# A change to a kernel

A Trainium2 kernel in Tile. Each change is traced through the code before it is run; then its result is given, and at the end why.

## The inputs

From the reference program:

~~~python
kernel_name = 'mk_perceiver_d4_seqx_r4_16a352'
~~~

The reference program's inputs, by name, type and shape:

~~~text
x: float32 [2, 64, 256]
ctx_768: float32 [2, 1024, 192]
mask_BxS2_bk0: bool [2, 1024]
L0_xattn_ln_x_g: float32 [192]
L0_xattn_ln_x_b: float32 [192]
L0_xattn_ln_l_g: float32 [256]
L0_xattn_ln_l_b: float32 [256]
L0_xattn_qn_g: float32 [64]
L0_xattn_kn_g: float32 [64]
L0_xattn_Wq: float32 [256, 256]
L0_xattn_Wkv: float32 [512, 192]
L0_xattn_Wlkv: float32 [512, 256]
L0_xattn_Wo: float32 [256, 256]
L0_xattn_bo: float32 [256]
L0_attn_Wq: float32 [256, 512]
L0_attn_Wkv: float32 [256, 128]
L0_attn_Wo: float32 [512, 256]
L0_attn_norm_w: float32 [256]
L0_attn_norm_b: float32 [256]
L0_attn_out_norm_w: float32 [256]
L0_attn_out_norm_b: float32 [256]
L0_ffn_router_w: float32 [8, 256]
L0_ffn_w1: float32 [8, 256, 512]
L0_ffn_w2: float32 [8, 512, 256]
L1_xattn_Wq: float32 [256, 256]
L1_xattn_bq: float32 [256]
L1_xattn_Wk: float32 [192, 256]
L1_xattn_bk: float32 [256]
L1_xattn_Wv: float32 [192, 256]
L1_xattn_bv: float32 [256]
L1_xattn_Wo: float32 [256, 256]
L1_xattn_bo: float32 [256]
L1_attn_W: float32 [32, 256]
L1_attn_b: float32 [32]
L1_ffn_gate_w: float32 [256, 8]
L1_ffn_w1: float32 [8, 256, 1024]
L1_ffn_b1: float32 [8, 1024]
L1_ffn_w2: float32 [8, 1024, 256]
L1_ffn_b2: float32 [8, 256]
L2_xattn_w_q: float32 [256, 1024]
L2_xattn_w_k: float32 [192, 1024]
L2_xattn_w_v: float32 [192, 1024]
L2_xattn_w_o: float32 [1024, 256]
L2_xattn_b_o: float32 [256]
L2_attn_qkv_w: float32 [256, 768]
L2_attn_qkv_b: float32 [768]
L2_attn_qn_scale: float32 [16]
L2_attn_qn_bias: float32 [16]
L2_attn_kn_scale: float32 [16]
L2_attn_kn_bias: float32 [16]
L2_attn_ttt_gate: float32 [256, 1024]
L2_attn_ttt_val: float32 [256, 1024]
L2_attn_ttt_proj: float32 [1024, 256]
L2_attn_proj_w: float32 [256, 256]
L2_attn_proj_b: float32 [256]
L2_ffn_router_w: float32 [8, 256]
L2_ffn_w_gate: float32 [8, 512, 256]
L2_ffn_w_up: float32 [8, 512, 256]
L2_ffn_w_down: float32 [8, 256, 512]
L3_xattn_Wq: float32 [256, 256]
L3_xattn_bq: float32 [256]
L3_xattn_Wk: float32 [192, 256]
L3_xattn_bk: float32 [256]
L3_xattn_Wv: float32 [192, 256]
L3_xattn_bv: float32 [256]
L3_xattn_W1: float32 [256, 512]
L3_xattn_b1: float32 [512]
L3_xattn_W2: float32 [512, 256]
L3_xattn_b2: float32 [256]
L3_attn_Wz: float32 [256, 256]
L3_attn_bz: float32 [256]
L3_attn_Wh: float32 [256, 256]
L3_attn_bh: float32 [256]
L3_ffn_Wg: float32 [256, 8]
L3_ffn_bg: float32 [8]
L3_ffn_W0: float32 [8, 256, 1024]
L3_ffn_b0: float32 [8, 1024]
L3_ffn_W1: float32 [8, 256, 1024]
L3_ffn_b1: float32 [8, 1024]
L3_ffn_W2: float32 [8, 1024, 256]
L3_ffn_b2: float32 [8, 256]
~~~

## The kernel

This version passes the check below. Parts that the changes do not touch are left out, as marked.

~~~python
from contextlib import ExitStack, contextmanager
import concourse.bass as bass
import concourse.tile as tile
from concourse import mybir
from concourse.masks import make_identity
from concourse._compat import with_exitstack
F32 = mybir.dt.float32
U8 = mybir.dt.uint8
BF16 = mybir.dt.bfloat16
U32 = mybir.dt.uint32
AF = mybir.ActivationFunctionType
ALU = mybir.AluOpType
AX = mybir.AxisListType
PSUM = bass.MemoryType.PSUM
ET = mybir.EngineType
P = 128
D = 256
NB = 2
# ... lines 19 to 37 left out
    at, places = 0, {}
# ... lines 39 to 43 left out
COL, N_COL = _places(_COL)
SMALL, N_SMALL = _places(_SMALL)
@with_exitstack
def tile_perceiver(ctx: ExitStack, tc: tile.TileContext, i: dict, out: bass.AP):
    nc = tc.nc
    const = ctx.enter_context(tc.tile_pool(name="const", bufs=1))
    xpool = ctx.enter_context(tc.tile_pool(name="x", bufs=2))
    tok = ctx.enter_context(tc.tile_pool(name="tok", bufs=2))
    small = ctx.enter_context(tc.tile_pool(name="small", bufs=4))
    wpool = ctx.enter_context(tc.tile_pool(name="w", bufs=1))
    def stage_pool(**given):
        return tc.tile_pool(reuse_waits="tile", **given)
# ... lines 56 to 67 left out
    def bank():
        return psum_now["b"].tile([P, 512], F32, tag="b", name="bank")
    def two_banks():
        return psum_now["a"].tile([P, 1024], F32, tag="a", name="two_banks")
    def stat(n=1, name="stat"):
        return small.tile([P, n], F32, tag=f"s{n}", bufs=12 if n == 1 else 4, name=name)
    turn = [0]
    def evacuate(dst, src, on_vector=False):
# ... lines 76 to 92 left out
    W_BUFS = {"w8": 6, "w4": 4, "w2": 6}
    def weight(name, index=None):
        src = i[name] if index is None else i[name][index]
# ... lines 96 to 108 left out
    ctxA = const.tile([P, NB, 2, 512], F32, name="ctxA")
    ctxB = const.tile([P, NB, 512], F32, name="ctxB")
    l1f_b2 = const.tile([8, D], F32, name="l1f_b2")
    l3f_b2 = const.tile([8, D], F32, name="l3f_b2")
    nc.scalar.dma_start(cols, i["cols"])
    nc.scalar.dma_start(ctx_gb, i["ctx_gb"])
    def row(name):
        at, n = ROW[name]
        return rows[:, at : at + n]
    def col(name, k=0):
        at, _ = COL[name]
        return cols[:, at + k : at + k + 1]
    def router(name, c):
        at, n = SMALL[name]
        return routers[:, c, at : at + n]
    ident = const.tile([P, P], F32, name="ident")
# ... lines 125 to 129 left out
    ones = const.tile([P, P], F32, name="ones")
# ... lines 131 to 135 left out
        channel_multiplier=1,
# ... lines 137 to 139 left out
        channel_multiplier=-1,
# ... lines 141 to 149 left out
    place = const.tile([P, 1], F32, name="place")
    nc.gpsimd.iota(
        place, pattern=[[0, 1]], base=0, channel_multiplier=1,
        allow_small_or_imprecise_dtypes=True,
# ... lines 154 to 157 left out
        bit = bits[:, k : k + 1]
# ... lines 159 to 168 left out
    iota8 = const.tile([P, 8], F32, name="iota8")
    nc.gpsimd.iota(
        iota8, pattern=[[1, 8]], base=0, channel_multiplier=0,
        allow_small_or_imprecise_dtypes=True,
# ... lines 173 to 175 left out
        nc.scalar.activation(junk, behind, func, scale=0.0)
    def rstd_of(var, n=1, then=None, bias=eps, scale=1.0):
        root, r = stat(n, "root"), stat(n, "rstd")
        nc.scalar.activation(root, var, AF.Sqrt, bias=bias, scale=scale)
        if then is not None:
            table_for(then, root[:, 0:1])
        nc.vector.reciprocal(r, root)
        return r
    def layernorm(src, name="xl", tag="xl", twice=False, then=None):
        st = stat(6, "bn_st")
        nc.vector.bn_stats(st, src)
        mv = stat(2, "bn_mv")
# ... lines 188 to 196 left out
        return transposed(xl, 2, on_vector=True)
    def transposed(src, n, pool=tok, tag="xT", name="xT", on_vector=False):
        t = pool.tile([P, n, P], F32, tag=tag, name=name)
        for at in range(0, n, 4):
# ... lines 201 to 210 left out
    def accumulate(dst, pairs):
        for k, (lhsT, rhs) in enumerate(pairs):
            nc.tensor.matmul(dst, lhsT, rhs, start=(k == 0), stop=(k == len(pairs) - 1))
    def residual(x, ps, bias=None):
        base = x
        if bias is not None:
            base = tok.tile([P, D], F32, tag="xb", name="x_bias")
            nc.gpsimd.tensor_tensor(base, x, bias, ALU.add)
        new = xpool.tile([P, D], F32, tag="x", name="x_new")
        nc.vector.tensor_tensor(new, ps, base, ALU.add)
        return new
    @contextmanager
    def in_written_order(behind=None):
        traced = nc.cur_bb.bb.instructions
        first = len(traced)
        last = {}
        for ins in reversed(traced):
            if ins.engine == ET.PE:
                last[ET.PE] = ins
                break
        yield last
        def put_behind(ins, other):
            tc.add_manual_dep(
                ins, other.name,
                mybir.DependencyInfo(
                    mybir.DependencyClass.NoSync, mybir.DependencyReason.DATA
                ),
                reason="in_written_order",
            )
        for ins in nc.cur_bb.bb.instructions[first:]:
            if ins.engine in (ET.PE, ET.DVE, ET.Activation, ET.Pool):
                if ins.engine in last:
                    put_behind(ins, last[ins.engine])
                elif behind and ins.engine == ET.PE:
                    for other in behind.values():
                        if other.engine != ET.Pool:
                            put_behind(ins, other)
                last[ins.engine] = ins
    def keep_busy(n, ps=None):
        if ps is None:
            ps = bank()
        for _ in range(n):
            nc.tensor.matmul(ps[:, :D], ones, ctxA[:, 0, 0, :D], start=True, stop=True)
    waiting = []
    def later(work=None):
        if waiting:
            waiting.pop()()
        if work is not None:
            waiting.append(work)
    def gate(xT, name, bias=None):
        ps = bank()
        accumulate(ps[:, :8], [(xT[:, c, :], router(name, c)) for c in range(2)])
        lg = stat(8, "logits")
# ... lines 264 to 267 left out
        best = stat(8, "best")
        nc.vector.max(best, lg)
        diff, th, w = stat(name="g_d"), stat(name="g_t"), stat(2, "top_w")
        nc.vector.tensor_tensor(diff, best[:, 0:1], best[:, 1:2], ALU.subtract)
        nc.scalar.activation(th, diff, AF.Tanh, scale=0.5)
        at = small.tile([P, 8], U32, tag="at", name="at")
        nc.vector.max_index(at, best, lg)
        atf = stat(8, "atf")
# ... lines 276 to 278 left out
        comb, second = stat(8, "comb"), stat(8, "second")
# ... lines 280 to 284 left out
        ps = bank()
        nc.tensor.transpose(ps[0:8, :P], comb, ident)
        cT = tok.tile([8, P], F32, tag="cT", name="cT")
        nc.vector.tensor_copy(cT, ps[0:8, :P])
        ps = bank()
# ... lines 290 to 292 left out
        def __init__(self, x, comb):
            self.x, self.comb = x, comb
# ... lines 295 to 302 left out
    def features(xT, w, at, n):
        ps = bank()
        for f in range(n):
            accumulate(
                ps[:, f * P : (f + 1) * P],
                [(w[:, c, (at + f) * P : (at + f + 1) * P], xT[:, c, :]) for c in range(2)],
            )
        return ps
    half = [slice(64 * n, 64 * n + 64) for n in range(2)]
    def context_values(ps, w, b, t, us=(0, 1)):
# ... lines 313 to 322 left out
        def __init__(self, v_pool, bk):
            self.kT = {}
            self.v = v_pool.tile([P, NB, 2, 4, D], F32, name="n_v")
            self.bk = bk
        def room(self, pool, pieces):
            for c, b in pieces:
                self.kT[c, b] = pool.tile([P, 2, 512], F32, name=f"n_kT{c}{b}")
# ... lines 330 to 404 left out
    def steps(work, n=9):
        for _, _ in zip(range(n), work):
            pass
    PAIRS, OVER = 4, 4
# ... lines 409 to 446 left out
        def less_sums_of(self, name):
            at = SMALL[name][0] - SMALL["l1f"][0]
            return self.less_sums[:, at : at + 8]
    class Shelf:
        def __init__(self, name, order, place, more=None, over="more"):
            self.name, self.order, self.place, self.more = name, order, place, more
            self.over = over
            self.at = {}
        def room(self, tag, n):
            if tag == "more":
                return self.more.tile([P, n], F32, name="more_w")
            return wpool.tile([P, n], F32, tag=tag, bufs=W_BUFS[tag], name=f"{self.name}_w_sb")
        def keep(self, key, t, wide):
            self.at[key] = lambda c, f: t[:, c * wide + f.start : c * wide + f.stop]
        def load(self, r):
            for n in self.order:
                src = i[f"{self.name}_w{n}"]
                _, _, chunks, wide = src.shape
                for j in range(2):
                    t = self.room(self.place(r, n), chunks * wide)
                    nc.sync.dma_start(t, src[r + PAIRS * j].rearrange("p c f -> p (c f)"))
                    self.keep((r, j, n), t, wide)
        def fetch(self, j, n, index, pool):
            src = i[f"{self.name}_w{n}"]
            _, _, chunks, wide = src.shape
            if pool is None:
                t = self.room(self.over, chunks * wide)
            else:
                t = pool.tile([P, chunks * wide], F32, name=f"m_w{n}")
            nc.gpsimd.indirect_dma_start(
                t, None, src.rearrange("e p c f -> (e p) (c f)"),
                bass.IndirectOffsetOnAxis(ap=index[:, j : j + 1], axis=0),
                bounds_check=8 * P - 1, oob_is_err=False,
            )
            self.keep((OVER, j, n), t, wide)
    def quarter_tile(j):
        return slice(j * 32, j * 32 + 32), j
    class Level:
        def __init__(self, name, act, width, gated, least, biases=None, b2=None, bias=None):
            self.name, self.act, self.width, self.gated = name, act, width, gated
            self.least, self.step = least, 64 - least
            self.biases, self.b2, self.bias = biases, b2, bias
        def room_for_sums(self):
            low, high = slice(0, 512), slice(512, 1024)
            ps = two_banks()
            if self.width == 512:
                return [[(ps[:, low], 1, low, 0), (ps[:, high], 1, high, 1)]]
            if not self.gated:
                return [[(ps[:, low], 1, low, 0), (ps[:, high], 1, high, 1)]]
            other = two_banks()
            return [
                [(ps[:, low], 1, low, 0), (ps[:, high], 0, low, 2)],
                [(other[:, low], 1, high, 1), (other[:, high], 0, high, 3)],
            ]
        def tiles_of(self, equal):
            if equal:
                return [(slice(j * 64, j * 64 + 64), j) for j in range(2)]
            if self.least == 0:
                return [(slice(0, P), 1)]
            return [(quarter_tile(j)[0], min(j, 1)) for j in range(4)]
    def experts(level, x, shelf, pool, over_pool, fill):
        count, width, name = consts.count, level.width, level.name
        turns = width // 512
        from_slot = pool.tile([P, OVER + 1, P], F32, name="from_slot")
        pick = pool.tile([P, PAIRS, P], F32, name="m_pick")
        slot_w = pool.tile([P, PAIRS, P], F32, name="slot_w")
        cT = tok.tile([8, P], F32, tag="cT", name="cT")
        acc = bank()[:, :D]
        xg, hT, y, own, prods, split = {}, {}, {}, {}, {}, {}
# ... lines 516 to 534 left out
        def gates(r, half, h):
            if r not in prods:
                prods[r] = pool.tile([P, width], F32, name="m_prod", bufs=2)
            if not level.gated:
                for k, (part, _, _, _) in enumerate(half):
                    nc.scalar.activation(prods[r][:, k * 512 : k * 512 + 512], part, level.act)
                return
            g = pool.tile([P, 512], F32, name="m_g", bufs=2)
            nc.scalar.activation(g, half[0][0], level.act)
            nc.vector.tensor_tensor(
                prods[r][:, h * 512 : h * 512 + 512], half[1][0], g, ALU.mult
            )
        def gather(r, chosen=None):
            ps = bank()
            for c in range(2):
                nc.tensor.matmul(
                    ps[:, c * P : (c + 1) * P], xl[:, c * P : (c + 1) * P],
                    pick[:, r] if chosen is None else chosen, start=True, stop=True,
                )
            xg[r] = pool.tile([P, 2, P], F32, name="m_xg", bufs=2)
            nc.scalar.copy(xg[r].rearrange("p c s -> p (c s)"), ps[:, : 2 * P])
        def turn(r, k):
            if k == 0:
                hT[r] = pool.tile([P, width // P, P], F32, name="m_hT", bufs=2)
            ps = bank()
            for f in range(4):
                nc.tensor.transpose(
                    ps[:, f * P : (f + 1) * P],
                    prods[r][:, (4 * k + f) * P : (4 * k + f + 1) * P], ident,
                )
            dst = hT[r][:, 4 * k : 4 * k + 4].rearrange("p f s -> p (f s)")
            if k or turns == 1:
                nc.vector.tensor_copy(dst, ps)
            else:
                nc.scalar.copy(dst, ps)
# ... lines 570 to 577 left out
        def take_y(r, ps):
            y[r] = pool.tile([P, D], F32, name="m_y", bufs=2)
            nc.scalar.copy(y[r], ps[:, :D])
# ... lines 581 to 583 left out
        def scatter(r):
            nc.tensor.matmul(
                acc, from_slot[:, r], y[r], start=(r == 0 and level.b2 is None),
                stop=(r >= PAIRS - 1), skip_group_check=True,
            )
        def read_split(r):
            split[r] = nc.values_load(
                split_at[0:1, r : r + 1], engines=[ET.PE], min_val=0, max_val=1,
                skip_runtime_bounds_check_because="a comparison wrote it",
            )
# ... lines 594 to 600 left out
        with in_written_order() as done:
# ... lines 602 to 604 left out
            xT = tok.tile([P, 2, P], F32, tag="xT", name="xT")
# ... lines 606 to 611 left out
            xl = tok.tile([P, D], F32, tag="xl", name="xl")
# ... lines 613 to 615 left out
            lg, best = stat(8, "logits"), stat(8, "best")
# ... lines 617 to 624 left out
            at = small.tile([P, 8], U32, tag="at", name="at")
            nc.vector.max_index(at, best, lg)
            atf = stat(8, "atf")
            nc.vector.tensor_copy(atf, at)
            first, second, mask = (pool.tile([P, 8], F32, name=f"m_m{k}") for k in range(3))
# ... lines 630 to 633 left out
            away = pool.tile([P, 8], F32, name="m_away")
            nc.vector.tensor_scalar(away, mask, 1024.0, -1024.0, ALU.mult, ALU.add)
            diff, th, w = stat(name="g_d"), stat(name="g_t"), stat(2, "top_w")
# ... lines 637 to 644 left out
            pos, number, limit = (
                pool.tile([P, 8], F32, name=n) for n in ("m_pos", "m_number", "m_limit")
            )
            equal = pool.tile([P, PAIRS], F32, name="m_equal")
            split_at = small.tile([P, PAIRS], U32, tag="split", name="split")
# ... lines 650 to 659 left out
            def picked(r):
                nc.vector.tensor_scalar(
                    pick[:, r], count, pos[:, PAIRS + r : PAIRS + r + 1], None, ALU.is_equal
                )
                nc.vector.scalar_tensor_tensor(
                    pick[:, r, :64], count[:, :64], pos[:, r : r + 1], pick[:, r, :64],
                    ALU.is_equal, ALU.add,
                )
# ... lines 668 to 693 left out
            comb = stat(8, "comb")
# ... lines 695 to 708 left out
            more = pool.tile([P, 8], F32, name="m_more")
# ... lines 710 to 714 left out
            sums = level.room_for_sums()
        def ways_back():
            ps = bank()
            for k in range(PAIRS):
                nc.tensor.transpose(ps[:, k * P : (k + 1) * P], slot_w[:, k], ident)
            nc.scalar.copy(from_slot[:, :PAIRS].rearrange("p r s -> p (r s)"), ps)
            if level.b2 is not None:
                ps = bank()
                nc.tensor.transpose(ps[0:8, :P], comb, ident)
                nc.scalar.copy(cT, ps[0:8, :P])
        def open_sums(r):
            sums = level.room_for_sums()
# ... lines 727 to 730 left out
        def over_features():
# ... lines 732 to 752 left out
            place = stat(2, "place_over")
# ... lines 754 to 757 left out
            over, over_w, one_w = (
                pool.tile([P, P], F32, name=n) for n in ("over", "over_w", "one_w")
# ... lines 760 to 773 left out
            sums = level.room_for_sums()
# ... lines 775 to 789 left out
        def over_outputs(index):
            for k in range(turns):
                turn(OVER, k)
            po = bank()
# ... lines 794 to 798 left out
        seen = done
        for h, half in enumerate(sums):
            by_tiles(0, seen, lambda tiles: hidden(0, half, tiles))
            with in_written_order() as seen:
# ... lines 803 to 805 left out
                if half is sums[-1]:
# ... lines 807 to 812 left out
                    sums = open_sums(1)
        for r in range(1, PAIRS):
            for h, half in enumerate(sums):
                by_tiles(r, seen, lambda tiles: hidden(r, half, tiles))
                with in_written_order() as seen:
# ... lines 818 to 820 left out
                    if h == len(sums) - 1:
                        if r + 1 < PAIRS:
                            gather(r + 1)
                        po = bank()
            by_tiles(r - 1, seen, lambda tiles: out_of(r - 1, po, tiles))
            with in_written_order() as seen:
# ... lines 827 to 829 left out
                if r + 1 < PAIRS:
                    sums = open_sums(r + 1)
                if r == PAIRS - 1:
                    some = nc.values_load(
                        any_over[0:1, 0:1],
                        engines=[ET.PE, ET.Activation, ET.DVE, ET.Pool],
                        min_val=0, max_val=1,
                        skip_runtime_bounds_check_because="a comparison wrote it",
                    )
                else:
                    scatter(r - 1)
        with tc.If(some == 0) as none:
            pass
        with none.Else():
            with in_written_order(seen):
                index = over_features()
        with in_written_order(seen) as seen:
            scatter(PAIRS - 2)
            fill(4)
            po = bank()
        by_tiles(PAIRS - 1, seen, lambda tiles: out_of(PAIRS - 1, po, tiles))
        with in_written_order() as seen:
            take_y(PAIRS - 1, po)
            fill(5)
            scatter(PAIRS - 1)
        with tc.If(some == 0) as none:
            pass
        with none.Else():
# ... lines 858 to 863 stand in the diff
        name="l0x_prep", bufs=2
    ) as prep, in_written_order():
        xh = pool.tile([P, NB, 2, 4, CD + 1], F32, name="xh")
        cx_dram = i["ctx"].rearrange("p (b n t) d -> p b n t d", b=NB, n=2)
        wv = pool.tile([CH + 1, 2, D], F32, name="l0x_wv")
        m8 = pool.tile([P, NB, NK], U8, name="m8")
        wk = weight("l0x_wk")
        wlkv = weight("l0x_wlkv")
        wq = weight("l0x_wq")
        for b in range(NB):
            nc.sync.dma_start(ctxA[:, b], i["ctxA"][:, b])
# ... lines 875 to 880 left out
        nc.sync.dma_start(m8, i["mask"].partition_broadcast(P))
# ... lines 882 to 887 left out
        nc.sync.dma_start(l3f_b2, i["l3f_b2"])
# ... lines 889 to 907 left out
        parts = list(enumerate((slice(0, P), half[0])))
        LAT = 4
        groups = [(b, t) for b in range(NB) for t in (0, 2)]
        mv, rstd, kq, rn = {}, {}, {}, {}
# ... lines 912 to 931 left out
        def statistics(g):
            b, t = groups[g]
            mv[g] = small.tile([P, 4, 2], F32, tag="cx_mv", name="cx_mv")
            for k in range(4):
                st = stat(6, "bn_st")
# ... lines 937 to 965 left out
        def sums(g):
# ... lines 967 to 1037 left out
        def softmax(k):
            main, extra = sc[k]
            b, _ = k
# ... lines 1041 to 1064 left out
        def weigh(k):
            b, _ = k
            po = bank()
# ... lines 1068 to 1100 left out
        ps = bank()
# ... lines 1102 to 1185 left out
        ps = bank()
# ... lines 1187 to 1189 left out
    kv1.room(ahead1.enter_context(stage_pool(name="l1x_k", bufs=1)), pieces)
    fill = [kv1.keys(0, 0), kv1.keys(0, 1), kv1.keys(1, 0), kv1.values(1, 2)]
    steps(fill[0], 3)
    with psum(2, 4), stage_pool(name="l0a", bufs=1) as pool, in_written_order():
        wq, wkv, wo = weight("l0a_wq"), weight("l0a_wkv"), weight("l0a_wo")
        xl = layernorm(x, twice=True, then=AF.Exp)
        xlT = pool.tile([P, 2, P], F32, name="l0a_xT")
        base = tok.tile([P, D], F32, tag="xb", name="x_bias")
        nc.gpsimd.tensor_tensor(base, x, row("l0a_ob"), ALU.add)
        steps(fill[1], 2)
        ps = bank()
# ... lines 1201 to 1206 left out
        ps = features(xlT, wkv, 0, 1)
# ... lines 1208 to 1219 left out
        ps = bank()
# ... lines 1221 to 1281 left out
        ps = bank()
# ... lines 1283 to 1288 left out
        st, mv = stat(6, "bn_st"), stat(2, "bn_mv")
# ... lines 1290 to 1302 left out
    with psum(2, 4), stage_pool(name="l0f", bufs=2) as pool:
# ... lines 1304 to 1329 left out
        at = COL[bq][0]
# ... lines 1331 to 1385 left out
        def turn(u, k, busy=0):
            t = u % 4
            pT[u, k] = att.tile(
                [P, 4, P], F32, tag=f"pT{t}{k}", bufs=1 if 2 * k + 1 <= t else 2,
                name="pT",
            )
            ps = bank()
            keep_busy(busy, ps)
            turn_into(ps, u, k)
            return ps
# ... lines 1396 to 1411 left out
            wide = att.tile([P, 4, 32], F32, tag="wide", bufs=2, name="wide")
# ... lines 1413 to 1423 left out
        def weigh(g, k, wide=None):
# ... lines 1425 to 1436 left out
        def heads_of(g, weighed=None):
# ... lines 1438 to 1495 left out
        ahead.enter_context(stage_pool(name="l3x_v", bufs=1, side="right")), "l3x_bk"
    )
    kv3.wv = weight("l3x_wv")
    fill = [kv3.values_of(0, 0), kv3.values_of(0, 1), kv3.values(0, 2), kv3.values(1, 0)]
    with psum(3, 2), stage_pool(name="l1x", bufs=1) as pool, stage_pool(
        name="l1x_att", bufs=3
    ) as att:
# ... lines 1503 to 1506 left out
        ps = bank()
# ... lines 1508 to 1510 left out
    consts = Counting(ctx.enter_context(stage_pool(name="counting", bufs=1)))
# ... lines 1512 to 1515 left out
    shelf = Shelf(
        "l1f", (1, 2), lambda r, n: "more" if (r, n) in ((1, 2), (2, 1)) else "w8",
        bias_scope.enter_context(stage_pool(name="l1f_more", bufs=4)),
    )
# ... lines 1520 to 1752 left out
    ) as nsp:
# ... lines 1754 to 1836 left out
        def opened(w, inT, more=(), ps=None, feats=range(8)):
            if ps is None:
                ps = two_banks()
            for f in feats:
                terms = [(w[:, c, f * P : (f + 1) * P], inT[:, c, :]) for c in range(2)]
                terms += [(chunk(rows_, f), e) for rows_, e in more]
                for k, (lhsT, rhs) in enumerate(terms):
                    nc.tensor.matmul(
                        chunk(ps, f), lhsT, rhs, start=(f % 4 == 0 and k == 0), stop=False,
                        skip_group_check=True,
                    )
            return ps
        def closed(ps, rows_, e):
            for f in range(8):
                nc.tensor.matmul(
                    chunk(ps, f), chunk(rows_, f), e, start=False, stop=True,
                    skip_group_check=True,
# ... lines 1854 to 1868 left out
        parts = [slice(0, 512), slice(512, 1024)]
        def hidden(a, bps, sig, s, hT, then=None, olds=None):
# ... lines 1871 to 1896 left out
        class Chain:
            def __init__(self, name, gram, m, part):
                self.name, self.m = name, m
                self.n = nsp.tile([P, P], F32, tag=f"{name}_n", bufs=1, name="ns_n0")
                nc.scalar.copy(self.n, gram)
                junk = nsp.tile([P, P], F32, tag="j", bufs=1, name="ns_junk")
                nc.vector.scalar_tensor_tensor(
                    junk, gram, 1.0, m, ALU.mult, ALU.mult, accum_out=part
                )
# ... lines 1906 to 1964 left out
        for step in range(STEPS):
            sig, s, hT = act("sig", "sig"), act("s", "s"), act(f"hT{step}", f"hT{step}")
# ... lines 1967 to 2058 left out
        hT = act("h", "h")
        hidden(a, bps, act("sg1", "sig"), act("s", "s"), hT)
        ps = bank()
        for k, old in enumerate(past):
            over_features(chunk(ps, k), old["hT"], hT)
# ... lines 2064 to 2066 left out
        for c in range(2):
            accumulate(
                chunk(ps, c),
                [(w_proj[:, f, c * P : (c + 1) * P], chunk(hT, f)) for f in range(8)]
                + [(chunk(old["y"], c), chunk(cross, k)) for k, old in enumerate(past)],
            )
        oT = pool.tile([P, D], F32, tag="dp0", name="l2t_oT")
        nc.scalar.copy(oT, ps[:, :D])
        ps = bank()
        accumulate(ps[:, :D], [(chunk(oT, c), w_out[:, c, :]) for c in range(2)])
        x = residual(x, ps[:, :D], row("l2t_pb"))
    kv3.room(ahead.enter_context(stage_pool(name="l3x_k2", bufs=1)), [(0, 1), (1, 1)])
    more_scope = ExitStack()
    shelf = Shelf(
        "l2f", (1, 2), lambda r, n: "w8" if n == 1 else "w4" if r < 1 else "more",
        more_scope.enter_context(stage_pool(name="l2f_more", bufs=5)),
    )
# ... lines 2084 to 2091 stand in the diff
            steps(last, (0, 2, 1, 1, 0, 0)[k])
            steps(rest, (0, 0, 0, 0, 2, 2)[k])
            keep_busy((1, 0, 1, 1, 0, 0)[k])
        x = experts(Level("l2f", AF.Silu, 512, True, 32), x, shelf, pool, pool, fill_l2f)
    more_scope.close()
    with psum(3, 2), stage_pool(name="l3x", bufs=1) as pool, stage_pool(
        name="l3x_att", bufs=3
    ) as att:
        wq, w1, w2, wz, wh = l3x_w
# ... lines 2101 to 2103 left out
        hT = [pool.tile([P, P], F32, name=f"l3x_hT{f}") for f in range(4)]
        with in_written_order():
            ps = [bank(), bank()]
            for c in range(2):
                for f in range(4):
                    nc.tensor.matmul(
                        ps[f % 2][:, f // 2 * P : (f // 2 + 1) * P],
                        w1[:, c, f * P : (f + 1) * P], oT[:, c, :],
                        start=(c == 0 and f < 2), stop=(c == 1), skip_group_check=True,
                    )
            for f in range(4):
                src = ps[f % 2][:, f // 2 * P : (f // 2 + 1) * P]
                if f % 2:
                    nc.scalar.activation(
                        hT[f], src, AF.Relu, bias=col("l3x_b1", f), scale=1.0
                    )
                else:
                    nc.vector.tensor_scalar(
                        hT[f], src, col("l3x_b1", f), 0.0, ALU.add, ALU.max
                    )
            ps = bank()
            accumulate(ps[:, :D], [(hT[f], w2[:, f, :]) for f in range(4)])
# ... lines 2126 to 2135 stand in the diff
            keep_busy(3)
            xlT = turned_rows(xl)
            keep_busy(1)
            psz = features(xlT, wz, 0, 2)
            psh = features(xlT, wh, 0, 2)
            z = pool.tile([P, 2, P], F32, name="l3a_z")
            a = pool.tile([P, 2, P], F32, name="l3a_a")
            u = pool.tile([P, 2, P], F32, name="l3a_u")
            h = pool.tile([P, 2, P], F32, name="l3a_h")
            nbz = stat(2, "l3a_nbz")
# ... lines 2146 to 2148 left out
            for c in range(2):
                nc.scalar.activation(
                    z[:, c, :], psz[:, c * P : (c + 1) * P], AF.Sigmoid, bias=col("l3a_bz", c), scale=1.0
                )
                nc.scalar.activation(
                    a[:, c, :], psz[:, c * P : (c + 1) * P], AF.Sigmoid, bias=nbz[:, c : c + 1],
                    scale=-1.0,
# ... lines 2156 to 2161 left out
            for c in range(2):
                for b in range(NB):
                    r = slice(b * S, (b + 1) * S)
                    nc.vector.tensor_tensor_scan(
                        h[:, c, r], a[:, c, r], u[:, c, r], 0.0, ALU.mult, ALU.add
                    )
            keep_busy(7)
            ps = bank()
            for c in range(2):
# ... lines 2171 to 2182 stand in the diff
    import numpy as np
    g = {k: np.asarray(v) for k, v in inputs.items()}
    def rows_first(w, p=128):
        *lead, r, n = w.shape
        k = len(lead)
        w = w.reshape(*lead, r // p, p, n)
        return w.transpose(*range(k), k + 1, k, k + 2)
    def column(v):
        return v.reshape(-1, 128).T
    def two_parts(w):
        return np.stack([w[:128], np.concatenate([w[128:], w[128:]])], axis=1)
    def turned(w):
        return np.roll(w.reshape(*w.shape[:-1], -1, 128), 64, axis=-1).reshape(w.shape)
    def both(w):
        parts = [v.reshape(*v.shape[:-1], -1, 128) for v in (w, turned(w))]
        return np.stack(parts, axis=-2).reshape(*w.shape[:-1], -1)
    def two_parts_turned(w):
        t = turned(w)
        return np.stack([w[:128], t[:128], np.concatenate([w[128:], t[128:]])], axis=1)
    def flat(a):
        return a.reshape(*a.shape[:-2], -1)
    a = {}
    a["x"] = g["x"].reshape(128, 256)
    ctx = g["ctx_768"].reshape(2048, 192)
    a["ctx"] = ctx.reshape(16, 128, 192).transpose(1, 0, 2)
    a["ctxA"] = ctx.T[:128].reshape(128, 2, 2, 512)
    a["ctxB"] = ctx.T[128:].reshape(64, 2, 2, 512).transpose(2, 0, 1, 3).reshape(128, 2, 512)
# ... lines 2210 to 2238 left out
    a["l1f_bs"] = np.zeros((64, 512), np.float32)
    for h in range(2):
        a["l1f_bs"][32 * h : 32 * h + 8] = g[p + "b1"].reshape(8, 2, 512)[:, h]
    p = "L2_xattn_"
    a["l2x_wq"] = rows_first(g[p + "w_q"])
    wk = g[p + "w_k"].T
    a["l2x_wk"] = rows_first(np.concatenate([wk, wk[:, 128:]], axis=1))
    a["l2x_wv"] = rows_first(g[p + "w_v"], 96)
    a["l2x_wo"] = rows_first(g[p + "w_o"])
    p = "L2_attn_"
    a["l2t_qkv"] = rows_first(g[p + "qkv_w"])
    a["l2t_gate"] = rows_first(g[p + "ttt_gate"])
    a["l2t_val"] = rows_first(g[p + "ttt_val"])
    a["l2t_proj"] = rows_first(g[p + "ttt_proj"])
    a["l2t_projT"] = rows_first(g[p + "ttt_proj"].T)
    a["l2t_pw"] = rows_first(g[p + "proj_w"])
    p = "L2_ffn_"
    up = np.concatenate([g[p + "w_gate"], g[p + "w_up"]], axis=1)
    a["l2f_w1"] = rows_first(up.transpose(0, 2, 1))
    a["l2f_w2"] = rows_first(g[p + "w_down"].transpose(0, 2, 1))
    p = "L3_xattn_"
    a["l3x_wq"] = rows_first(both(g[p + "Wq"]))
    a["l3x_wk"] = two_parts_turned(g[p + "Wk"])
    a["l3x_wv"] = two_parts(g[p + "Wv"])
    a["l3x_w1"] = rows_first(g[p + "W1"])
    a["l3x_w2"] = rows_first(g[p + "W2"])
    p = "L3_attn_"
# ... lines 2266 to 2280 stand in the diff
            g["L3_ffn_Wg"], g["L1_attn_W"].T,
        ],
        axis=1,
    ))
    row = {
        "l0x_bo": g["L0_xattn_bo"], "l0a_ow": g["L0_attn_out_norm_w"],
        "l0a_ob": g["L0_attn_out_norm_b"], "l1x_bo": g["L1_xattn_bo"], "l1a_b": g["L1_attn_b"],
        "l2x_bo": g["L2_xattn_b_o"], "l2t_qkvb": g["L2_attn_qkv_b"],
        "l2t_pb": g["L2_attn_proj_b"], "l3x_b2": g["L3_xattn_b2"], "l3f_bg": g["L3_ffn_bg"],
    }
    a["rows"] = np.concatenate([row[name] for name, _ in _ROW])
    by_head = lambda n: np.stack([np.tile(g[f"L2_attn_{m}_{n}"], 8) for m in ("qn", "kn")], axis=1)
    twice = lambda v: np.concatenate([v, v]).reshape(128, 1)
    col = {
# ... lines 2295 to 2299 left out
        "l1x_bq": column(both(g["L1_xattn_bq"])), "l1x_bk": column(both(g["L1_xattn_bk"])),
        "l1x_bv": column(g["L1_xattn_bv"]),
        "l3x_bq": column(both(g["L3_xattn_bq"])), "l3x_bk": column(both(g["L3_xattn_bk"])),
        "l3x_bv": column(g["L3_xattn_bv"]), "l3x_b1": column(g["L3_xattn_b1"]),
        "l3a_bz": column(g["L3_attn_bz"]), "l3a_bh": column(g["L3_attn_bh"]),
        "l2t_scale": by_head("scale"), "l2t_bias": by_head("bias"),
# ... lines 2306 to 2323 left out
~~~

## The check

Each version is built for the chip and then run in the instruction-level simulator with its race detector on. The run must end, and the outputs must be finite and agree with the reference within bounds. A version can fail by a data race, a semaphore race, a deadlock, NaN or inf, wrong values, a read of memory that it has not written, or a refusal by the build. The simulator fills memory that was never written with NaN and refuses most reads of bytes that still belong to an earlier tile. Tile gives a tile its slot at its first write; tiles of one tag take their slots in the order in which the code first writes them, while other ready work may be reordered; a deadlock over slots is found when the kernel is built. The race detector takes semaphore waits and drains, with what follows from them, as order. Queue order serves between TensorE's matmuls and transposes, except in the row-tile case below; on another engine it does not order a compute instruction's write after an earlier compute instruction's read, whatever the distance. It also counts as data races, when nothing orders them, two engines on one PSUM bank and 32-partition quadrant, reads included; two matmuls from different row tiles of one tiling mode into one bank and quadrant; and two Pool instructions in which different Q7 cores both read or both write the same 16 partitions, the cores being counted from each operand's start partition. A wait on an engine's compute instruction covers its earlier compute instructions. Most reads of SBUF or PSUM bytes last written under another tensor's name are refused, padding included.

## Change 1, to the kernel above

~~~diff
--- before.py
+++ after.py
@@ -858,6 +858,305 @@
             with in_written_order(seen):
                 over_outputs(index)
         return residual(x, acc)
+    GROUPS = (4, 2, 1)
+    class LoneLevel:
+        def __init__(self, name, act, unit, gated, pool, rows_of_biases, b2=None, bias=None):
+            self.name, self.act, self.unit, self.gated = name, act, unit, gated
+            self.hidden = unit // 2 if gated else unit
+            self.b2, self.bias = b2, bias
+            self.slots = pool.tile([P, P], F32, name="slots0")
+            nc.gpsimd.iota(
+                self.slots, pattern=[[1, P]], base=0, channel_multiplier=0,
+                allow_small_or_imprecise_dtypes=True,
+            )
+            self.bit5, self.bit6 = (pool.tile([P, P], F32, name=f"bit{k}") for k in (5, 6))
+            for t, n in ((self.bit5, 32), (self.bit6, 64)):
+                nc.gpsimd.iota(
+                    t, pattern=[[0, P // 2 // n], [-n, 2], [0, n]], base=0, channel_multiplier=0,
+                    allow_small_or_imprecise_dtypes=True,
+                )
+            self.biases = {}
+            self.pool, self.rows_of_biases = pool, rows_of_biases
+            row_of = pool.tile([P, 1], F32, name="row_of")
+            nc.vector.scalar_tensor_tensor(
+                row_of, consts.p32, 33.0, consts.p, ALU.mult, ALU.subtract
+            )
+            self.owner = {}
+            for g in GROUPS:
+                t = pool.tile([P, P], F32, name=f"owner{g}")
+                nc.gpsimd.iota(
+                    t, pattern=[[P // g, g], [0, P // g]], base=0, channel_multiplier=0,
+                    allow_small_or_imprecise_dtypes=True,
+                )
+                nc.vector.tensor_scalar(t, t, row_of, None, ALU.is_equal)
+                self.owner[g] = t
+        def load(self, e):
+            t = self.pool.tile([P, self.unit], F32, name="lone_bs", bufs=4)
+            for k in range(4):
+                nc.sync.dma_start(t[32 * k : 32 * k + 4], self.rows_of_biases[:, e])
+            self.biases[e] = t
+    class LoneShelf:
+        def __init__(self, name, place, more=None):
+            self.name, self.place, self.more = name, place, more
+            self.w1, self.w2 = {}, {}
+        def room(self, tag, n):
+            if tag == "more":
+                return self.more.tile([P, n], F32, name="more_w")
+            return wpool.tile([P, n], F32, tag=tag, bufs=W_BUFS[tag], name=f"{self.name}_w_sb")
+        def load(self, e):
+            src = i[f"{self.name}_w1"]
+            self.w1[e] = []
+            for c in range(2):
+                t = self.room(self.place(e), src.shape[3])
+                nc.sync.dma_start(t, src[e, :, c])
+                self.w1[e].append(t)
+            src = i[f"{self.name}_w2"]
+            self.w2[e] = self.room(self.place(e), src.shape[2] * src.shape[3])
+            nc.sync.dma_start(self.w2[e], src[e].rearrange("p c f -> p (c f)"))
+    def lone_experts(level, x, shelf, pool, fill):
+        name, unit, hidden = level.name, level.unit, level.hidden
+        blocks = hidden // P
+        last_e = 7
+        acc = bank()[:, :D]
+        cT = tok.tile([8, P], F32, tag="cT", name="cT")
+        slot_w = pool.tile([P, 8, P], F32, name="slot_w")
+        from_slot = pool.tile([P, 8, P], F32, name="from_slot")
+        pick, xg, sums, prods, hT, y, split = {}, {}, {}, {}, {}, {}, {}
+        def picked(e):
+            pick[e] = pool.tile([P, P], F32, name="m_pick", bufs=8)
+            nc.vector.tensor_scalar(
+                pick[e], level.slots, pos[:, e : e + 1], None, ALU.is_equal
+            )
+        def weighed(e):
+            k = slice(e, e + 1)
+            t = slot_w[:, e]
+            nc.vector.scalar_tensor_tensor(
+                t, level.bit5, less64[:, k], level.slots, ALU.mult, ALU.add
+            )
+            nc.vector.scalar_tensor_tensor(t, level.bit6, less128[:, k], t, ALU.mult, ALU.add)
+            nc.vector.tensor_scalar(t, t, pos[:, k], comb[:, k], ALU.is_equal, ALU.mult)
+        def gather(e):
+            ps = bank()
+            for c in range(2):
+                nc.tensor.matmul(
+                    ps[:, c * P : (c + 1) * P], xl[:, c * P : (c + 1) * P], pick[e],
+                    start=True, stop=True,
+                )
+            return ps
+        def take_x(e, ps):
+            xg[e] = pool.tile([P, 2, P], F32, name="m_xg", bufs=2)
+            nc.scalar.copy(xg[e].rearrange("p c s -> p (c s)"), ps[:, : 2 * P])
+        def read_split(e):
+            split[e] = nc.values_load(
+                split_at[0:1, e : e + 1], engines=[ET.PE], min_val=0, max_val=2,
+                skip_runtime_bounds_check_because="a comparison wrote it",
+            )
+        def by_groups(e, behind, work, none=None):
+            with tc.If(split[e] == 2) as quarters:
+                with in_written_order(behind):
+                    work(4)
+            with quarters.Else():
+                with tc.If(split[e] == 1) as halves:
+                    with in_written_order(behind):
+                        work(2)
+                with halves.Else():
+                    with in_written_order(behind):
+                        work(1)
+        def room_for_sums(e):
+            if unit == 512:
+                a, b = two_banks(), two_banks()
+                sums[e] = [a[:, :512], a[:, 512:], b[:, :512], b[:, 512:]]
+            else:
+                a = two_banks()
+                sums[e] = [a[:, :512], a[:, 512:]]
+        def features(e, g):
+            w = P // g
+            each = 4 // g * unit
+            n = min(512, each)
+            for k in range(each // n):
+                rows_ = slice(32 * k, 32 * k + 4)
+                nc.tensor.matmul(
+                    sums[e][k][:, :n], level.owner[g][rows_],
+                    level.biases[e][rows_, :n], start=True, stop=False,
+                    skip_group_check=True,
+                )
+            for k in range(each // n):
+                for c in range(2):
+                    for j in range(g):
+                        at = j * each + k * n
+                        nc.tensor.matmul(
+                            sums[e][k][j * w : j * w + w, :n], xg[e][:, c, :w],
+                            shelf.w1[e][c][:, at : at + n], start=False, stop=(c == 1),
+                            skip_group_check=True,
+                        )
+        def gates(e, h):
+            if h == 0:
+                prods[e] = pool.tile([P, 4, hidden], F32, name="m_prod", bufs=2)
+            both = [s.rearrange("p (b u) -> p b u", u=unit) for s in sums[e]]
+            half = prods[e][:, 2 * h : 2 * h + 2]
+            g = pool.tile([P, 2, hidden], F32, name="m_g", bufs=2)
+            for k in range(2):
+                src = both[2 * h + k]
+                nc.scalar.activation(g[:, k : k + 1], src[:, :, :hidden], level.act)
+                nc.vector.tensor_tensor(
+                    half[:, k : k + 1], src[:, :, hidden:], g[:, k : k + 1], ALU.mult
+                )
+        def turn(e, ps, h):
+            flat = prods[e][:, 2 * h : 2 * h + 2].rearrange("p b u -> p (b u)")
+            for m in range(2 * blocks):
+                nc.tensor.transpose(
+                    ps[:, m * P : (m + 1) * P], flat[:, m * P : (m + 1) * P], ident
+                )
+        def take_turned(e, ps, h):
+            if h == 0:
+                hT[e] = pool.tile([P, 8, P], F32, name="m_hT")
+            dst = hT[e][:, 4 * h : 4 * h + 4].rearrange("p f s -> p (f s)")
+            if h == 0:
+                nc.vector.tensor_copy(dst, ps)
+            else:
+                nc.scalar.copy(dst, ps)
+        def outputs(e, g, ps):
+            w, n = P // g, 4 // g * blocks
+            for m in range(n):
+                for j in range(g):
+                    at = (j * n + m) * D
+                    nc.tensor.matmul(
+                        ps[j * w : j * w + w, :D], hT[e][:, m, j * w : j * w + w],
+                        shelf.w2[e][:, at : at + D], start=(m == 0), stop=(m == n - 1),
+                        skip_group_check=True,
+                    )
+        def take_y(e, ps):
+            y[e] = pool.tile([P, D], F32, name="m_y", bufs=2)
+            nc.scalar.copy(y[e], ps[:, :D])
+        def scatter(e):
+            nc.tensor.matmul(
+                acc, from_slot[:, e], y[e], start=False, stop=(e == last_e),
+                skip_group_check=True,
+            )
+        def ways_back(h):
+            ps = bank()
+            for k in range(4):
+                nc.tensor.transpose(ps[:, k * P : (k + 1) * P], slot_w[:, 4 * h + k], ident)
+            nc.scalar.copy(from_slot[:, 4 * h : 4 * h + 4].rearrange("p r s -> p (r s)"), ps)
+        with in_written_order() as done:
+            ps = bank()
+            for c in range(2):
+                nc.tensor.transpose(ps[:, c * P : (c + 1) * P], x[:, c * P : (c + 1) * P], ident)
+            xT = tok.tile([P, 2, P], F32, tag="xT", name="xT")
+            st, mv = stat(6, "bn_st"), stat(2, "bn_mv")
+            nc.vector.bn_stats(st, x)
+            nc.vector.bn_aggr(mv, st)
+            nc.vector.tensor_copy(xT.rearrange("p c t -> p (c t)"), ps[:, :D])
+            r_ = rstd_of(mv[:, 1:2], 1, level.act)
+            fill(0)
+            xl = tok.tile([P, D], F32, tag="xl", name="xl")
+            nc.vector.tensor_scalar(xl, x, mv[:, 0:1], r_, ALU.subtract, ALU.mult)
+            ps = bank()
+            accumulate(ps[:, :8], [(xT[:, c, :], router(name, c)) for c in range(2)])
+            lg, best = stat(8, "logits"), stat(8, "best")
+            nc.vector.scalar_tensor_tensor(
+                lg, consts.less_sums_of(name), mv[:, 0:1], ps[:, :8], ALU.mult, ALU.add
+            )
+            if level.bias is None:
+                nc.vector.tensor_scalar(lg, lg, r_, None, ALU.mult)
+            else:
+                nc.vector.scalar_tensor_tensor(lg, lg, r_, level.bias, ALU.mult, ALU.add)
+            nc.vector.max(best, lg)
+            at = small.tile([P, 8], U32, tag="at", name="at")
+            nc.vector.max_index(at, best, lg)
+            atf = stat(8, "atf")
+            nc.vector.tensor_copy(atf, at)
+            first, second, mask = (pool.tile([P, 8], F32, name=f"m_m{k}") for k in range(3))
+            nc.vector.tensor_scalar(first, iota8, atf[:, 0:1], None, ALU.is_equal)
+            nc.vector.scalar_tensor_tensor(
+                mask, iota8, atf[:, 1:2], first, ALU.is_equal, ALU.add
+            )
+            away = pool.tile([P, 8], F32, name="m_away")
+            nc.vector.tensor_scalar(away, mask, 1024.0, -1025.0, ALU.mult, ALU.add)
+            diff, th, w = stat(name="g_d"), stat(name="g_t"), stat(2, "top_w")
+            nc.vector.tensor_tensor(diff, best[:, 0:1], best[:, 1:2], ALU.subtract)
+            nc.scalar.activation(th, diff, AF.Tanh, scale=0.5)
+            fill(1)
+            ps = bank()
+            nc.tensor.matmul(ps[:, 8:16], ones, mask, start=True, stop=True)
+            nc.tensor.matmul(ps[:, :8], consts.upto, mask, start=True, stop=False)
+            nc.tensor.matmul(ps[:, :8], ident, away, start=False, stop=True)
+            fill(2)
+            less64, less128, wide, pos = (
+                pool.tile([P, 8], F32, name=n) for n in ("m_64", "m_128", "m_wide", "m_pos")
+            )
+            split_at = small.tile([P, 8], U32, tag="split", name="split")
+            nc.vector.tensor_copy(pos, ps[:, :8])
+            picked(0)
+            for t, n in ((less64, 32.0), (less128, 64.0)):
+                nc.vector.tensor_scalar(t, ps[:, 8:16], n, None, ALU.is_le)
+            nc.vector.scalar_tensor_tensor(wide, less64, 1.0, less128, ALU.mult, ALU.add)
+            nc.vector.tensor_copy(split_at, wide)
+            take_x(0, gather(0))
+            read_split(0)
+            picked(1)
+            take_x(1, gather(1))
+            nc.vector.tensor_scalar(w[:, 0:1], th, 0.5, 0.5, ALU.mult, ALU.add)
+            nc.vector.tensor_scalar(w[:, 1:2], th, -0.5, 0.5, ALU.mult, ALU.add)
+            nc.vector.tensor_scalar(second, iota8, atf[:, 1:2], None, ALU.is_equal)
+            comb = stat(8, "comb")
+            nc.vector.tensor_scalar(comb, first, w[:, 0:1], None, ALU.mult)
+            nc.vector.scalar_tensor_tensor(comb, second, w[:, 1:2], comb, ALU.mult, ALU.add)
+            for e in range(4):
+                if e > 1:
+                    picked(e)
+                weighed(e)
+            room_for_sums(0)
+        by_groups(0, done, lambda g: features(0, g))
+        with in_written_order() as seen:
+            gates(0, 0)
+            ways_back(0)
+            ps = bank()
+            nc.tensor.transpose(ps[0:8, :P], comb, ident)
+            nc.scalar.copy(cT, ps[0:8, :P])
+            nc.tensor.matmul(acc, cT, level.b2, start=True, stop=False, skip_group_check=True)
+            gates(0, 1)
+            read_split(1)
+            room_for_sums(1)
+        for e in range(8):
+            if e < last_e:
+                by_groups(e + 1, seen, lambda g: features(e + 1, g))
+            with in_written_order() as seen:
+                if e < last_e:
+                    gates(e + 1, 0)
+                else:
+                    fill(4)
+                turned = [bank(), bank()]
+                turn(e, turned[0], 0)
+                take_turned(e, turned[0], 0)
+                if e < last_e:
+                    gates(e + 1, 1)
+                if e == 0:
+                    for k in range(4, 8):
+                        picked(k)
+                        weighed(k)
+                elif e == 1:
+                    ways_back(1)
+            with tc.If(split[e] == 0):
+                with in_written_order(seen):
+                    turn(e, turned[1], 1)
+            with in_written_order() as seen:
+                if e:
+                    scatter(e - 1)
+                take_turned(e, turned[1], 1)
+                if e + 2 < 8:
+                    take_x(e + 2, gather(e + 2))
+                    read_split(e + 2)
+                po = bank()
+            by_groups(e, seen, lambda g: outputs(e, g, po))
+            with in_written_order() as seen:
+                take_y(e, po)
+                if e + 2 < 8:
+                    room_for_sums(e + 2)
+        with in_written_order(seen):
+            fill(5)
+            scatter(last_e)
+        return residual(x, acc)
     ahead1 = ExitStack()
     kv1 = NarrowKeysAhead(ahead1.enter_context(stage_pool(name="l1x_v", bufs=1)), "l1x_bk")
     with psum(2, 4), stage_pool(name="l0x", bufs=1) as pool, stage_pool(
@@ -2084,8 +2383,9 @@
     for r in range(PAIRS):
         shelf.load(r)
     l3x_w = [weight(n) for n in ("l3x_wq", "l3x_w1", "l3x_w2", "l3a_wz", "l3a_wh")]
-    last_shelf = Shelf("l3f", (1, 0, 2), lambda r, n: "more" if r % 2 else "w8", over="w8")
+    last_shelf = LoneShelf("l3f", lambda e: "more" if e // 2 % 2 else "w8")
     last_shelf.load(0)
+    last_shelf.load(1)
     with psum(2, 4), stage_pool(name="l2f", bufs=1) as pool:
         last, rest = kv3.keys(1, 0), kv3.keys(1, 1)
         def fill_l2f(k):
@@ -2126,10 +2426,12 @@
         x = residual(x, ps[:, :D], row("l3x_b2"))
     ahead.close()
     last_shelf.more = ctx.enter_context(stage_pool(name="l3f_more", bufs=6))
-    last_shelf.load(1)
-    last_const = ctx.enter_context(stage_pool(name="l3f_const", bufs=1))
-    l3f_bs = last_const.tile([P, 512], F32, name="l3f_bs")
-    nc.sync.dma_start(l3f_bs, i["l3f_bs"])
+    last_shelf.load(2)
+    last_shelf.load(3)
+    last_level = LoneLevel(
+        "l3f", AF.Silu, 512, True, ctx.enter_context(stage_pool(name="l3f_const", bufs=1)),
+        i["l3f_bs"], l3f_b2, row("l3f_bg"),
+    )
     with psum(2, 4), stage_pool(name="l3a", bufs=1) as pool:
         with in_written_order():
             xl = layernorm(x, then=AF.Sigmoid)
@@ -2171,12 +2473,13 @@
                 nc.tensor.transpose(ps[:, c * P : (c + 1) * P], h[:, c, :], ident)
             keep_busy(1)
             x = residual(x, ps[:, :D])
-    last_shelf.load(2)
-    last_shelf.load(3)
+    for e in range(8):
+        if e > 3:
+            last_shelf.load(e)
+        last_level.load(e)
     with psum(2, 4), stage_pool(name="l3f", bufs=1) as pool:
-        x = experts(
-            Level("l3f", AF.Silu, 1024, True, 0, biases=l3f_bs, b2=l3f_b2, bias=row("l3f_bg")),
-            x, last_shelf, pool, None, lambda k: keep_busy((1, 4, 2, 2, 2, 1)[k]),
+        x = lone_experts(
+            last_level, x, last_shelf, pool, lambda k: keep_busy((1, 4, 2, 2, 2, 1)[k])
         )
     nc.sync.dma_start(out, x)
 def layout(inputs):
@@ -2266,15 +2569,14 @@
     a["l3a_wz"] = rows_first(g[p + "Wz"].T)
     a["l3a_wh"] = rows_first(g[p + "Wh"].T)
     p = "L3_ffn_"
-    a["l3f_w0"] = rows_first(g[p + "W0"])
-    a["l3f_w1"] = rows_first(g[p + "W1"])
+    def by_quarters(gate, up):
+        parts = [v.reshape(*v.shape[:-1], 4, 1, 256) for v in (gate, up)]
+        return np.concatenate(parts, axis=-2).reshape(*gate.shape[:-1], -1)
+    a["l3f_w1"] = rows_first(by_quarters(g[p + "W1"], g[p + "W0"]))
     a["l3f_w2"] = rows_first(g[p + "W2"])
     a["l3f_b2"] = g[p + "b2"]
-    a["l3f_bs"] = np.zeros((128, 512), np.float32)
-    for k, name in enumerate(("b1", "b0")):
-        for h in range(2):
-            at = 32 * (2 * k + h)
-            a["l3f_bs"][at : at + 8] = g[p + name].reshape(8, 2, 512)[:, h]
+    bs = by_quarters(g[p + "b1"], g[p + "b0"]).reshape(8, 4, 512)
+    a["l3f_bs"] = bs.transpose(1, 0, 2)
     a["routers"] = rows_first(np.concatenate(
         [
             g["L0_ffn_router_w"].T, g["L1_ffn_gate_w"], g["L2_ffn_router_w"].T,
~~~

### Trace

1. The hunks in order.
- Hunk 1 adds `LoneLevel` (`slots`, `bit5`, `bit6`, `row_of`, `owner[g]`, bias tiles `lone_bs` with bufs=4), `LoneShelf` (tags "w8" and "more_w") and `lone_experts` (PSUM tags "a" and "b", nested `tc.If` on `split[e]`).
- Hunk 2 swaps in `LoneShelf` and loads experts 0 and 1 before stage l2f.
- Hunk 3 loads experts 2 and 3 and builds `LoneLevel` in `l3f_const`.
- Hunk 4 loads experts 4 to 7 and all eight bias tiles, then calls `lone_experts` under `psum(2, 4)`.
- Hunk 5 lays out `l3f_w1` and `l3f_bs` by quarters (256 gate, 256 up) and drops `l3f_w0`.

2. Weight slots. Each expert takes three tiles of 2048 floats. Experts 0, 1 fill the six "w8" slots, 2, 3 the six "more" slots, 4, 5 reuse "w8", 6, 7 reuse "more". Expert 4's `w1` waits for `features(0)`, its `w2` for `features(1)`.

3. Bias slots against the sync queue. Hunk 4 writes the order: bs0, bs1, bs2, bs3, w4, bs4, w5, bs5, w6, bs6, w7, bs7. bs4 needs the slot of bs0, freed by `features(0)`. w6 waits for `features(2)` and `features(3)`, which need only bs0 to bs3 and w0 to w3, all earlier in the queue. w7 waits for `outputs(3)`, which follows `features(4)`, fed by w4 and bs4. The chain holds no cycle.

4. PSUM slots. The definition of `psum` is left out; `psum(2, 4)` fills eight banks as two "a" tiles and four "b" tiles. `room_for_sums` takes both "a" tiles per expert, and `features(e + 1)` comes after `gates(e, 1)`, their last reader. Of "b", `acc` holds one slot from the `cT` matmul on. Trip 0: `turned[0]`, `turned[1]`, the gather bank and `po`; `turned[0]` is released by `take_turned(0, ..., 0)` before `po` is written. Three slots suffice.

5. Bias rows. `t[32 * k : 32 * k + 4]` receives the four quarters of expert e, shape [4, 512]. `features` reads `level.biases[e][rows_, :n]` with the same `rows_`, so only written partitions are read. The four matmuls sit in row tiles 0, 32, 64, 96 and write `sums[e][0..3]`, four different banks. `consts.p32` and `consts.p` are defined in lines left out. With p32 = p mod 32, `row_of` = 33·p32 − p gives 32·r − 32·k at partition 32k + r. For g = 4, k = 0: column group j matches row j, quarter j. For g = 2, k = 1: 0 needs r = 1, 64 needs r = 3; the weights sit at `at = j * 1024 + 512`, quarters 1 and 3. The two agree.

6. `features` ranges. `each = 4 // g * unit` is 512 for g = 4, 1024 for g = 2, 2048 for g = 1, and `n = 512`. The loop `for k in range(each // n)` therefore runs 1, 2 or 4 times. With g = 4 only `sums[e][0]` is written; with g = 2 only `sums[e][0]` and `[1]`; only g = 1 writes all four banks.

7. Which branch runs? There are 128 tokens with two experts each, 256 assignments over 8 experts, a mean of 32. The smallest count is thus at most 32, so for at least one expert `less64` = 1 and `less128` = 1, `wide` = 2, and `by_groups` takes `work(4)`. A count above 64, needed for g = 1, can hold for at most three experts. At least five experts run g = 4 or g = 2, whatever the inputs.

8. `gates` against those writes. It stands outside every `tc.If`. `gates(e, 0)` reads `both[0]` and `both[1]`; `gates(e, 1)` reads `both[2]` and `both[3]`:
`nc.scalar.activation(g[:, k : k + 1], src[:, :, :hidden], level.act)` and the `tensor_tensor` on `src[:, :, hidden:]`.
Does any instruction write `sums[e][2]` and `[3]` on the g = 4 and g = 2 paths? `room_for_sums` only calls `two_banks()`; `features` stops at k = 0 or 1; no memset stands between. Tile b of that expert is never written under its name. Its slot holds the bytes of an earlier "a" tile, either the sums of an earlier expert or a tile of an earlier stage. For expert 0 with g = 4 the read of `sums[0][1]` in `gates(0, 0)` already meets such bytes; with g = 2 the read in `gates(0, 1)` does. If expert 0 had g = 1, the same read follows at the first smaller expert. The check refuses most reads of bytes last written under another tensor's name.

9. A second place of the same kind. `turn(e, turned[1], 1)` runs only under `tc.If(split[e] == 0)`, while `take_turned(e, turned[1], 1)` with `nc.scalar.copy(dst, ps)` runs always. For split 1 or 2 the bank `turned[1]` has no writer on the path, and the copy reads an earlier bank tile's data. This comes later in trip e than step 8.

10. Would the values matter? `outputs` reads `hT[e][:, m]` for m < `4 // g * blocks`, with `blocks` = 2: 2, 4 or 8 chunks. For g = 4 chunks 0, 1 come from `prods[:, 0]`, the written bank; for g = 2 chunks 0 to 3 come from written banks. The stale data never reaches `y`, so the fault lies in the read itself and not in the result.

11. Accumulation. The bias matmul carries `start=True` over 128 partitions, and the column tiles add with `start=False`. The Trainium skill, "PSUM — Partial Sum Buffer", states that a first matmul clears bits per bank and written quadrant; in `outputs` each j has its own quadrants, so `start=(m == 0)` clears only its own. `acc` opens with the `cT` matmul and every `scatter` adds.

12. Two engines on one bank. In `gates` ScalarE reads the gate half and VectorE the up half of one bank; the `tensor_tensor` takes `g[:, k : k + 1]` as input and so waits for the activation. It has one PSUM input only.

13. Slots and return path. `pos` = count − 1 for chosen tokens (with `upto` inclusive, defined in lines left out), and below −890 otherwise. `weighed` gives slot mod 32, mod 64 or the slot itself, so the partial outputs of the groups are summed in `scatter`. `pick` has bufs=8; `slot_w[:, 4:8]` is written in trip 0 and `ways_back(1)` in trip 1, ahead of `scatter(4)`. `hT` with one slot is rewritten only after `outputs(e - 1)`. The `w1` reads stay within 2048 (highest `at + n` = 2048), as do the `w2` reads, (7 + 1)·256.

14. Weighing. The reads of step 8 are certain on every schedule, since the counting of step 7 forces g = 4 or g = 2 for most experts; step 9 follows them. A refusal by the build over space or nested conditions is possible but is not shown by the printed lines. The forecast is a refused read of PSUM bytes belonging to an earlier tile, first in `gates`.

Verdict before the run: it reads memory that it has not written, or goes out of bounds (chance of passing: 7 in 100).

### Result

The version read memory that it had not written, or went out of bounds.

~~~text
RuntimeError: Attempt to read data for psum tensor two_banks_6144 (id: 523) accessed memory that's potentially conflicting with
  - two_banks_5680 (line 71, id: 492)
~~~

## Trying a fix

Step 8 found it: `two_banks_6144` is read by `gates` in a bank that `features` left unwritten; the bytes read were last written under `two_banks_5680`, to which line 71, the `return` in `two_banks`, belongs. Every bank needs a writer on every branch; step 9's `turned[1]` needs one too.

~~~diff
--- before.py
+++ after.py
@@ -974,9 +974,9 @@
             each = 4 // g * unit
             n = min(512, each)
-            for k in range(each // n):
+            for k in range(len(sums[e])):
                 rows_ = slice(32 * k, 32 * k + 4)
                 nc.tensor.matmul(
                     sums[e][k][:, :n], level.owner[g][rows_],
-                    level.biases[e][rows_, :n], start=True, stop=False,
+                    level.biases[e][rows_, :n], start=True, stop=(k >= each // n),
                     skip_group_check=True,
                 )
@@ -1138,8 +1138,5 @@
                 elif e == 1:
                     ways_back(1)
-            with tc.If(split[e] == 0):
-                with in_written_order(seen):
-                    turn(e, turned[1], 1)
-            with in_written_order() as seen:
+                turn(e, turned[1], 1)
                 if e:
                     scatter(e - 1)
~~~

With `unit` 512 the bias matmul now fills all 512 columns and 128 partitions of four banks on each branch, from written rows and in four different banks. `turned[1]` is filled before each copy. The unused chunks hold finite values that `outputs` never reads. The merged block keeps the order of the PSUM slots, so three free banks still suffice. What remains is a fault in the later branches or in the left-out lines that the early stop hid. Chance of passing: 77 in 100.

The patched version passed the check.

The run confirms that the two edits together suffice; it was not run on a chip. They cure both unwritten reads, but neither was tested alone, and no run showed the `turned[1]` fault. The message does not name `gates` as the reader, and "three free banks" rests on the left-out `psum`. The patch gives up the skipped transposes of `turn(e, turned[1], 1)`. With a `unit` of 256, the g = 4 branch would still leave the columns from 256 on unwritten.

## Why change 1 failed

The rule comes from the check: most reads of bytes last written under another tensor's name are refused, whether or not the values are used. Before the change, the sums were likely written over all 128 partitions on both sides of each split, as `tiles_of` suggests; the writing lines are left out.

By the code only the checker objects: `outputs` reads chunks below `4 // g * blocks`, which all come from written banks, so the stale values never reach `y` (not run on a chip).

The trace in hindsight. Step 8 decided it, resting on the trip counts of step 6 and the count of step 7 (four experts at 65 would need 260 of 256 assignments).

Step 4 assumed the meaning of `psum(2, 4)`, step 5 guessed `consts.p32` as p mod 32, and step 13 assumed an inclusive `upto`; all lie in left-out lines. The patched version keeps the indexing of steps 5 and 13, and its pass supports it in the simulator. The first run reached simulation, which settles step 14's doubt about a build refusal and the deadlock questions of steps 2 to 4. Step 9's fault was shown by no run: the first stopped at its message, and the patched version has a writer for `turned[1]` in every trip.

To carry over. When a freshly allocated tile is written inside `tc.If` branches of different extent and read outside them, compare the bytes that each branch writes with the bytes the reader covers. Most reads of a gap on the branch that runs are refused even when the values read are never used.
